# A change to a kernel

A Trainium2 kernel in raw Bass. Each change is traced through the code before it is run; then its result is given, and at the end why.

## The inputs

From the reference program:

~~~python
kernel_name = 'mk_conv_preact_d1_conv_nchw128_r2_94fca1'
~~~

The reference program's inputs, by name, type and shape:

~~~text
x: float32 [4, 64, 128, 128]
L0_conv_w_qkv: float32 [192, 64]
L0_conv_b_qkv: float32 [192]
L0_conv_w_dw: float32 [192, 1, 3, 3]
L0_conv_b_dw: float32 [192]
L0_conv_temperature: float32 [4, 1, 1]
L0_conv_w_mlp: float32 [64, 64]
L0_conv_b_mlp: float32 [64]
L0_conv_w_proj: float32 [64, 64]
L0_conv_b_proj: float32 [64]
~~~

## The kernel

This version passes the check below.

~~~python
from contextlib import ExitStack
import numpy as np
import concourse.bass as bass
from concourse import mybir
ALU = mybir.AluOpType
ACT = mybir.ActivationFunctionType
F32 = mybir.dt.float32
AX_X = mybir.AxisListType.X
B, C, H, W = 4, 64, 128, 128
HEADS, WS = 4, 8
HW = WS * WS
QKV = 3 * C
P = 2 * C
PAIRS = B // 2
TAPS = 9
EPS = 1e-5
BAND = 2 * WS
BANDS = H // BAND
CHUNKS = PAIRS * BANDS
COLS = W // WS
HALF = C // 2
NW = 4 * COLS
BATCH = 4
BATCHES = COLS // BATCH
STEPS = CHUNKS * BATCHES
PATCH = WS + 2
NPATCH = PATCH * PATCH
EDGES = 9
K = NPATCH + EDGES
FIXED = 3
WIDE = 2 * BATCH
STAT_ROWS = 512 // W
STATS = H // STAT_ROWS
SPLIT = 16
EDGE_CHUNKS = (1, BANDS - 1, BANDS, BANDS + 1, CHUNKS - 1)
NEG = -3.0e38
TAP_ROWS = 32
PX = 4
def units():
    order = [("build", n) for n in range(HW // PX)] + [("mean", 0), ("var", 0)]
    order += [("mix", 0, g) for g in range(COLS)] + [("dw", 0, v) for v in range(3 * HALF // SPLIT)]
    for i in range(STEPS):
        order += fillers(i)
    return {name: at for at, name in enumerate(order)}
def fillers(i):
    n, a = i // BATCHES + 1, i % BATCHES
    if n == CHUNKS:
        return []
    if a < 2:
        fill = [("mix", n, g) for g in range(8 * a, 8 * a + 8)]
    else:
        fill = [("dw", n, v) for v in range(3 * (a - 2), 3 * (a - 2) + 3)]
    if (n, a) == (BANDS - 1, 1):
        fill += [("mean", 1)]
    if (n, a) == (BANDS - 1, 2):
        fill += [("var", 1)]
    return fill
def build(nc, x, taps, hot, edges, weights, out):
    with ExitStack() as ctx:
        def sb(name, shape, dt=F32):
            return ctx.enter_context(nc.sbuf_tensor(name, shape, dt))
        def psum(name, shape):
            return ctx.enter_context(nc.psum_tensor(name, shape, F32))
        def sem(name):
            return ctx.enter_context(nc.semaphore(name))
        z = sb("z", [P, QKV, NW])
        dw = sb("dw", [P, QKV, HW])
        qkv = sb("qkv", [P, 2, 3, NW, HALF])
        staged = sb("staged", [P, 2, BAND, W])
        T = sb("T", [P, BAND + 2, W + 2])
        patches = sb("patches", [P, 2, COLS, NPATCH])
        seen = sb("seen", [P, 2, BAND // 2, W])
        scores = sb("scores", [P, WIDE, C])
        probs_t = sb("probs_t", [P, WIDE, C])
        v_t = sb("v_t", [P, BATCH * P])
        gate = sb("gate", [P, BATCH * P])
        mixed = sb("mixed", [P, 2, WS, BATCH * WS])
        neg_max = sb("neg_max", [P, WIDE])
        total = sb("total", [P, WIDE])
        inv_total = sb("inv_total", [P, WIDE])
        stats = sb("stats", [P, STATS, 6])
        mean_var = sb("mean_var", [P, 2])
        small = sb("small", [P, 8])
        zeros = sb("zeros", [P, 2 * (BAND + 2)])
        norm = sb("norm", [P, PAIRS, 2])
        sizes = (P, P, P, 2 * P, QKV, C, HW, 1)
        consts = sb("consts", [P, sum(sizes)])
        at = [sum(sizes[:n]) for n in range(len(sizes) + 1)]
        ident, group_mean, mlp, proj, w1, other_head, b_mlp, b_proj = (
            consts[:, at[n]:at[n + 1]] for n in range(len(sizes)))
        tap_w = sb("tap_w", [P, 3, QKV])
        hot_b = z[0:TAP_ROWS].rearrange("p c w -> p (c w)")[:, 0:HW * K].rearrange("p (x k) -> p x k", k=K)
        loaded = qkv[:].rearrange("p a k w c -> p (a k w c)").rearrange("p (r w) -> p r w", w=W)
        first = [loaded[:, n * BAND:(n + 1) * BAND] for n in range(6)] + [staged[:, n] for n in range(2)]
        work = [psum("work0", [P, 2, 512]), psum("work1", [P, 2, 512])]
        gate_ps = psum("gate_ps", [P, 512])
        turn_ps = psum("turn_ps", [P, 512])
        score_ps = psum("score_ps", [P, 2, 512])
        x_in = [sem(f"x_in{n}") for n in range(BANDS)]
        consts_in = sem("consts_in")
        taps_in = sem("taps_in")
        edges_in = sem("edges_in")
        t_in = sem("t_in")
        seen_in = [sem("seen_in0"), sem("seen_in1")]
        staged_in = [sem("staged_in0"), sem("staged_in1")]
        stored = [sem("stored0"), sem("stored1")]
        zeroed = sem("zeroed")
        taps_ready = sem("taps_ready")
        full = [sem("full0"), sem("full1")]
        free = [sem("free0"), sem("free1")]
        chain = sem("chain")
        first_copied = sem("first_copied")
        aggregated = sem("aggregated")
        centred = sem("centred")
        deviated = sem("deviated")
        seen_done = sem("seen_done")
        patches_ready = sem("patches_ready")
        gate_done = sem("gate_done")
        scores_done = sem("scores_done")
        v_t_done = sem("v_t_done")
        mix_done = sem("mix_done")
        proj_done = sem("proj_done")
        masked = sem("masked")
        max_ready = sem("max_ready")
        shifted = sem("shifted")
        exp_ready = sem("exp_ready")
        total_ready = sem("total_ready")
        inv_ready = sem("inv_ready")
        probs_ready = sem("probs_ready")
        probs_t_ready = sem("probs_t_ready")
        v_t_ready = sem("v_t_ready")
        gate_biased = sem("gate_biased")
        gate_ready = sem("gate_ready")
        table_loaded = sem("table_loaded")
        mixed_ready = sem("mixed_ready")
        out_ready = sem("out_ready")
        number = units()
        halves = x.rearrange("(j b) c h w -> j (b c) h w", j=PAIRS)
        bands = out.rearrange("(j b) c h w -> j (b c) h w", j=PAIRS)
        def wait_full(engine, unit):
            engine.wait_ge(full[number[unit] % 2], number[unit] // 2 + 1)
        def wait_free(engine, unit):
            engine.wait_ge(free[number[unit] % 2], number[unit] // 2 + 1)
        def buffer(unit):
            return number[unit] % 2
        def band_rows(n):
            top = (n % BANDS) * BAND - 1
            return max(top, 0), min(top + BAND + 2, H), max(-top, 0)
        def evacuate_mix(engine, copy, n, g):
            unit = ("mix", n, g)
            wait_full(engine, unit)
            copy(z[0:NPATCH, :, 4 * g:4 * g + 4].rearrange("p c (b t) -> p c b t", t=2),
                 work[buffer(unit)][0:NPATCH, :, 0:2 * QKV].rearrange("p t (b c) -> p c b t", b=2)
                 ).then_inc(free[buffer(unit)], 1)
        def evacuate_dw(engine, copy, n, v):
            unit = ("dw", n, v)
            if n > 1:
                engine.wait_ge(v_t_done, (n - 1) * BATCHES)
            wait_full(engine, unit)
            kind, at = kind_of(v)
            copy(qkv[:, n % 2, kind, :, at:at + SPLIT],
                 work[buffer(unit)][:].rearrange("p a (c w) -> p w (a c)", w=NW)
                 ).then_inc(free[buffer(unit)], 1)
        def kind_of(v):
            return (2, 0, 1)[v // (HALF // SPLIT)], v % (HALF // SPLIT) * SPLIT
        block = ctx.enter_context(nc.Block())
        @block.sync
        def _(sp):
            def load_t(n):
                sp.wait_ge(patches_ready, n)
                lo, hi, to = band_rows(n)
                sp.dma_start(T[:, to:to + hi - lo, 1:1 + W], halves[n // BANDS, :, lo:hi, :]).then_inc(t_in, 16)
            def prefill(n):
                if n < 2:
                    sp.wait_ge(seen_done, 2 * BANDS)
                else:
                    sp.wait_ge(stored[n % 2], (n // 2) * 16)
                rows = slice((n % BANDS) * BAND, (n % BANDS + 1) * BAND)
                sp.dma_start(staged[:, n % 2], halves[n // BANDS, :, rows, :]).then_inc(staged_in[n % 2], 16)
            def load_seen(h):
                if h >= 2:
                    sp.wait_ge(seen_done, 2 * BANDS + h - 1)
                rows = slice(h * (BAND // 2), (h + 1) * (BAND // 2))
                sp.dma_start(seen[:, h % 2], halves[1, :, rows, :]).then_inc(seen_in[h % 2], 16)
            def mark_edges(n):
                wait_full(sp, ("dw", n - 1, 5))
                which = 0 if n % BANDS == 0 else 2 if n % BANDS == BANDS - 1 else 1
                sp.dma_start(z[NPATCH + FIXED:K].rearrange("p c w -> p (c w)"),
                             edges[which, FIXED:]).then_inc(edges_in, 16)
            def store(n):
                sp.wait_ge(out_ready, (n + 1) * BATCHES)
                rows = slice((n % BANDS) * BAND, (n % BANDS + 1) * BAND)
                sp.dma_start(bands[n // BANDS, :, rows, :], staged[:, n % 2]).then_inc(stored[n % 2], 16)
            for n in range(BANDS):
                sp.dma_start(first[n], halves[0, :, n * BAND:(n + 1) * BAND, :]).then_inc(x_in[n], 16)
            prefill(0)
            prefill(1)
            load_t(1)
            load_seen(0)
            load_seen(1)
            for n in range(CHUNKS):
                if n + 1 in EDGE_CHUNKS:
                    mark_edges(n + 1)
                if n < 4:
                    load_seen(4 * n + 2)
                if n:
                    store(n - 1)
                    if n + 1 < CHUNKS:
                        prefill(n + 1)
                if n < 4:
                    load_seen(4 * n + 3)
                if n + 2 < CHUNKS:
                    load_t(n + 2)
                if n < 3:
                    load_seen(4 * n + 4)
                    load_seen(4 * n + 5)
            last = CHUNKS - 1
            for a in range(BATCHES):
                sp.wait_ge(out_ready, last * BATCHES + a + 1)
                columns = slice(a * BATCH * WS, (a + 1) * BATCH * WS)
                sp.dma_start(bands[PAIRS - 1, :, H - BAND:H, columns],
                             staged[:, last % 2, :, columns]).then_inc(stored[last % 2], 16)
            sp.wait_ge(stored[0], 16 * (CHUNKS // 2))
            sp.wait_ge(stored[1], 16 * (CHUNKS // 2 - 1 + BATCHES))
        @block.gpsimd
        def _(pool):
            nc.gpsimd.memset(zeros[:], 0.0).then_inc(zeroed, 1)
        @block.scalar
        def _(act):
            act.dma_start(tap_w[0:TAP_ROWS], taps).then_inc(taps_in, 16)
            act.dma_start(hot_b, hot).then_inc(taps_in, 16)
            act.dma_start(consts[:], weights).then_inc(consts_in, 16)
            act.dma_start(z[NPATCH:K].rearrange("p c w -> p (c w)"), edges[0]).then_inc(edges_in, 16)
            def copy(to, of):
                return nc.scalar.activation(to, of, ACT.Copy)
            def evacuate_build(n):
                unit = ("build", n)
                wait_full(act, unit)
                copy(dw[0:K, :, n * PX:(n + 1) * PX].rearrange("p c (a x) -> p a x c", a=2),
                     work[buffer(unit)][0:K, :, 0:2 * QKV].rearrange("p a (x c) -> p a x c", x=2)
                     ).then_inc(free[buffer(unit)], 1)
            def deviation(pair):
                wait_free(act, ("var", pair))
                nc.scalar.activation(small[:, 3:4], small[:, 2:3], ACT.Sqrt).then_inc(deviated, 1)
            def exponent(i):
                act.wait_ge(shifted, i + 1)
                nc.scalar.activation(scores[:], scores[:], ACT.Exp).then_inc(exp_ready, 1)
            def v_up(i):
                act.wait_ge(v_t_done, i + 1)
                if i:
                    act.wait_ge(mix_done, i)
                nc.scalar.activation(v_t[:], turn_ps[:], ACT.Copy).then_inc(v_t_ready, 1)
            def gelu(i):
                act.wait_ge(gate_biased, i + 1)
                nc.scalar.activation(gate[:], gate[:], ACT.Gelu).then_inc(gate_ready, 1)
                if i:
                    act.wait_ge(table_loaded, i)
                nc.scalar.activation(small[:, 7:8], zeros[:, 0:1], ACT.Exp).then_inc(table_loaded, 1)
            for n in range(HW // PX):
                evacuate_build(n)
            act.wait_ge(x_in[0], 16)
            act.wait_ge(x_in[1], 16)
            copy(T[:, 1:, 1:1 + W], loaded[:, 0:BAND + 1]).then_inc(first_copied, 1)
            deviation(0)
            act.wait_ge(zeroed, 1)
            for g in range(0, COLS, 2):
                evacuate_mix(act, copy, 0, g)
            for v in range(0, 6, 2):
                evacuate_dw(act, copy, 0, v)
            for i in range(STEPS):
                n, a = i // BATCHES + 1, i % BATCHES
                more = n < CHUNKS
                if more and a < 2:
                    evacuate_mix(act, copy, n, 8 * a)
                    evacuate_mix(act, copy, n, 8 * a + 1)
                if more and a >= 2:
                    evacuate_dw(act, copy, n, 3 * a - 6)
                exponent(i)
                if more and a < 2:
                    evacuate_mix(act, copy, n, 8 * a + 2)
                    evacuate_mix(act, copy, n, 8 * a + 3)
                if more and a >= 2:
                    evacuate_dw(act, copy, n, 3 * a - 5)
                v_up(i)
                if more and a < 2:
                    evacuate_mix(act, copy, n, 8 * a + 4)
                if (n, a) == (BANDS - 1, 3):
                    deviation(1)
                gelu(i)
        @block.vector
        def _(dve):
            links = [0]
            def copy(to, of):
                return nc.vector.tensor_copy(to, of)
            def link(ins):
                links[0] += 1
                ins.then_inc(chain, 1)
                dve.wait_ge(chain, links[0])
            def aggregate(pair):
                dve.wait_ge(seen_done, 2 * BANDS * (pair + 1))
                nc.vector.bn_aggr(mean_var[:], stats[:].rearrange("p n k -> p (n k)")).then_inc(aggregated, 1)
            def centre(pair):
                unit = ("mean", pair)
                wait_full(dve, unit)
                mean = norm[:, pair, 0:1]
                nc.vector.tensor_copy(mean, work[buffer(unit)][:, 0, 0:1]).then_inc(free[buffer(unit)], 1)
                wait_free(dve, unit)
                link(nc.vector.tensor_tensor(small[:, 0:1], mean_var[:, 0:1], mean, ALU.subtract))
                nc.vector.scalar_tensor_tensor(small[:, 1:2], small[:, 0:1], small[:, 0:1], mean_var[:, 1:2],
                                               op0=ALU.mult, op1=ALU.add).then_inc(centred, 1)
            def variance(pair):
                unit = ("var", pair)
                wait_full(dve, unit)
                nc.vector.tensor_scalar(small[:, 2:3], work[buffer(unit)][:, 0, 0:1], EPS, None,
                                        ALU.add).then_inc(free[buffer(unit)], 1)
            def normaliser(pair):
                dve.wait_ge(deviated, pair + 1)
                link(nc.vector.reciprocal(small[:, 4:5], small[:, 3:4]))
                link(nc.vector.scalar_tensor_tensor(small[:, 5:6], small[:, 4:5], small[:, 4:5], small[:, 2:3],
                                                    op0=ALU.mult, op1=ALU.mult))
                link(nc.vector.tensor_scalar(small[:, 5:6], small[:, 5:6], -0.5, 1.5, ALU.mult, ALU.add))
                link(nc.vector.tensor_tensor(norm[:, pair, 1:2], small[:, 4:5], small[:, 5:6], ALU.mult))
            def pad(edge, pair):
                size = edge.shape[1] * edge.shape[2]
                over = zeros[:, 0:size] if size <= 2 * (BAND + 2) else zeros[:, 0:1].to_broadcast([P, size])
                over = over.rearrange("p (r c) -> p r c", r=edge.shape[1])
                link(nc.vector.tensor_scalar(edge, over, norm[:, pair, 0:1], None, ALU.add))
            def normalise(n):
                pair, band = n // BANDS, n % BANDS
                if n:
                    dve.wait_ge(t_in, n * 16)
                else:
                    dve.wait_ge(zeroed, 1)
                    dve.wait_ge(first_copied, 1)
                if band == 0:
                    pad(T[:, :, 0:W + 2:W + 1], pair)
                    pad(T[:, 0:1, :], pair)
                if band == BANDS - 1:
                    pad(T[:, BAND + 1:, :], pair)
                if n:
                    wait_full(dve, ("mix", n - 1, COLS - 1))
                for b in range(2):
                    rows = T[:, b * WS:b * WS + PATCH, :]
                    line = rows.ap[1][0]
                    windows = bass.AP(rows.tensor, rows.offset, [rows.ap[0], [WS, COLS], [line, PATCH], [1, PATCH]])
                    last = nc.vector.tensor_scalar(patches[:, b].rearrange("p w (r c) -> p w r c", r=PATCH), windows,
                                                   norm[:, pair, 0:1], norm[:, pair, 1:2], ALU.subtract, ALU.mult)
                last.then_inc(patches_ready, 1)
            def look(h):
                dve.wait_ge(seen_in[h % 2], (h // 2 + 1) * 16)
                for r in range(2):
                    last = nc.vector.bn_stats(stats[:, 2 * h + r], seen[:, h % 2, 4 * r:4 * r + 4])
                last.then_inc(seen_done, 1)
            def mix(i):
                dve.wait_ge(mix_done, i + 1)
                dve.wait_ge(gate_ready, i + 1)
                if i:
                    dve.wait_ge(proj_done, i)
                for h in range(2):
                    last = nc.vector.tensor_tensor(
                        mixed[:, h].rearrange("p r (g c) -> p g r c", g=BATCH),
                        turn_ps[:].rearrange("p (g h r c) -> p h g r c", g=BATCH, h=2, c=WS)[:, h],
                        gate[:].rearrange("p (g h r c) -> p h g r c", g=BATCH, h=2, c=WS)[:, h], ALU.mult)
                last.then_inc(mixed_ready, 1)
            def scores_up(i):
                dve.wait_ge(scores_done, i + 1)
                if i:
                    dve.wait_ge(probs_t_ready, i)
                over = [P, 2, BATCH, C]
                nc.vector.tensor_tensor(scores[:].rearrange("p (h g) d -> p h g d", h=2),
                                        score_ps[:, :, 0:BATCH * C].rearrange("p h (g d) -> p h g d", d=C),
                                        other_head.unsqueeze(1).unsqueeze(1).to_broadcast(over),
                                        ALU.add).then_inc(masked, 1)
                dve.wait_ge(masked, i + 1)
                nc.vector.tensor_reduce(neg_max[:], scores[:], AX_X, ALU.max, negate=True).then_inc(max_ready, 1)
                dve.wait_ge(max_ready, i + 1)
                nc.vector.tensor_tensor(scores[:], scores[:], neg_max[:].unsqueeze(2).to_broadcast([P, WIDE, C]),
                                        ALU.add).then_inc(shifted, 1)
            def gate_up(i):
                dve.wait_ge(gate_done, i + 1)
                if i:
                    dve.wait_ge(mixed_ready, i)
                nc.vector.tensor_tensor(
                    gate[:].rearrange("p (w y) -> p w y", y=HW), gate_ps[:].rearrange("p (w y) -> p w y", y=HW),
                    b_mlp.unsqueeze(1).to_broadcast([P, WIDE, HW]), ALU.add).then_inc(gate_biased, 1)
            def divide(i):
                dve.wait_ge(exp_ready, i + 1)
                nc.vector.tensor_reduce(total[:], scores[:], AX_X, ALU.add).then_inc(total_ready, 1)
                dve.wait_ge(total_ready, i + 1)
                nc.vector.reciprocal(inv_total[:], total[:]).then_inc(inv_ready, 1)
                dve.wait_ge(inv_ready, i + 1)
                nc.vector.tensor_tensor(scores[:], scores[:], inv_total[:].unsqueeze(2).to_broadcast([P, WIDE, C]),
                                        ALU.mult).then_inc(probs_ready, 1)
            def turn(i):
                dve.wait_ge(probs_ready, i + 1)
                if i:
                    dve.wait_ge(mix_done, i)
                nc.vector.transpose(probs_t[:].rearrange("p w d -> p (w d)"),
                                    scores[:].rearrange("p w d -> p (w d)")).then_inc(probs_t_ready, 1)
            def residual(i):
                n, a = i // BATCHES, i % BATCHES
                dve.wait_ge(proj_done, i + 1)
                dve.wait_ge(staged_in[n % 2], (n // 2 + 1) * 16)
                to = staged[:, n % 2, :, a * BATCH * WS:(a + 1) * BATCH * WS]
                for b in range(2):
                    half = to[:, b * WS:(b + 1) * WS]
                    last = nc.vector.scalar_tensor_tensor(
                        half, score_ps[:, b, BATCH * C:].rearrange("p (r c) -> p r c", r=WS),
                        b_proj, half, op0=ALU.add, op1=ALU.add)
                last.then_inc(out_ready, 1)
            dve.wait_ge(taps_in, 16 * 2)
            wide = tap_w[0:TAP_ROWS]
            nc.vector.tensor_tensor(wide[:, 0], wide[:, 0], wide[:, 1], ALU.mult).then_inc(taps_ready, 1)
            dve.wait_ge(taps_ready, 1)
            nc.vector.tensor_tensor(wide[:, 0], wide[:, 0], wide[:, 2], ALU.mult).then_inc(taps_ready, 1)
            for n in range(BANDS):
                dve.wait_ge(x_in[n], 16)
                for r in range(BAND // STAT_ROWS):
                    last = nc.vector.bn_stats(stats[:, n * (BAND // STAT_ROWS) + r],
                                              first[n][:, r * STAT_ROWS:(r + 1) * STAT_ROWS])
                last.then_inc(seen_done, 2)
            dve.wait_ge(consts_in, 16)
            aggregate(0)
            centre(0)
            variance(0)
            normaliser(0)
            normalise(0)
            for g in range(1, COLS, 2):
                evacuate_mix(dve, copy, 0, g)
            normalise(1)
            for v in range(1, 6, 2):
                evacuate_dw(dve, copy, 0, v)
            for i in range(STEPS):
                n, a = i // BATCHES + 1, i % BATCHES
                if i:
                    mix(i - 1)
                if (n, a) == (BANDS - 1, 2):
                    centre(1)
                if (n, a) == (BANDS - 1, 3):
                    variance(1)
                scores_up(i)
                gate_up(i)
                divide(i)
                turn(i)
                if n < CHUNKS and a >= 2:
                    evacuate_dw(dve, copy, n, 3 * a - 4)
                if i:
                    residual(i - 1)
                if i < 2 * BANDS:
                    look(i)
                if i == 2 * BANDS:
                    aggregate(1)
                if (n, a) == (BANDS - 1, 3):
                    normaliser(1)
                if a == 3 and n + 1 < CHUNKS:
                    normalise(n + 1)
                if n < CHUNKS and a < 2:
                    for g in range(8 * a + 5, 8 * a + 8):
                        evacuate_mix(dve, copy, n, g)
            mix(STEPS - 1)
            residual(STEPS - 1)
        @block.tensor
        def _(pe):
            def take(unit):
                if number[unit] > 1:
                    pe.wait_ge(free[buffer(unit)], number[unit] // 2)
                return work[buffer(unit)]
            def build_dw(n):
                unit = ("build", n)
                to = take(unit)
                for m in range(PX):
                    last = nc.tensor.matmul(to[0:K, m // 2, m % 2 * QKV:(m % 2 + 1) * QKV], hot_b[:, n * PX + m, :],
                                            tap_w[0:TAP_ROWS, 0], start=True, stop=True)
                last.then_inc(full[buffer(unit)], 1)
            def group_mean_of(pair):
                unit = ("mean", pair)
                to = take(unit)
                pe.wait_ge(aggregated, pair + 1)
                nc.tensor.matmul(to[:, 0, 0:1], group_mean, mean_var[:, 0:1], start=True,
                                 stop=True).then_inc(full[buffer(unit)], 1)
            def group_var_of(pair):
                unit = ("var", pair)
                to = take(unit)
                pe.wait_ge(centred, pair + 1)
                nc.tensor.matmul(to[:, 0, 0:1], group_mean, small[:, 1:2], start=True,
                                 stop=True).then_inc(full[buffer(unit)], 1)
            def mix_channels(n, g):
                unit = ("mix", n, g)
                to = take(unit)
                if g == 0:
                    pe.wait_ge(patches_ready, n + 1)
                for b in range(2):
                    for t in range(2):
                        image = slice(t * C, (t + 1) * C)
                        last = nc.tensor.matmul(
                            to[0:NPATCH, t, b * QKV:(b + 1) * QKV],
                            patches[image, b, g], w1[image],
                            start=True, stop=True)
                last.then_inc(full[buffer(unit)], 1)
            def depthwise(n, v):
                unit = ("dw", n, v)
                to = take(unit)
                if v == 0:
                    wait_free(pe, ("build", HW // PX - 2))
                    wait_free(pe, ("build", HW // PX - 1))
                    wait_free(pe, ("mix", n, COLS - 2))
                    wait_free(pe, ("mix", n, COLS - 1))
                    pe.wait_ge(edges_in, 16 * (1 + sum(n >= m for m in EDGE_CHUNKS)))
                kind, at = kind_of(v)
                for m in range(SPLIT):
                    for h in range(2):
                        c = kind * C + h * HALF + at + m
                        last = nc.tensor.matmul(to[h * HW:(h + 1) * HW, m // 8, m % 8 * NW:(m % 8 + 1) * NW],
                                                dw[0:K, c, :], z[0:K, c, :], start=True, stop=True)
                last.then_inc(full[buffer(unit)], 1)
            def fill(units):
                for unit in units:
                    if unit[0] == "mix":
                        mix_channels(*unit[1:])
                    elif unit[0] == "dw":
                        depthwise(*unit[1:])
                    elif unit[0] == "mean":
                        group_mean_of(unit[1])
                    else:
                        group_var_of(unit[1])
            def qkv_of(n):
                wait_free(pe, ("dw", n, 4))
                wait_free(pe, ("dw", n, 5))
            def windows(i, g):
                at = 4 * (i % BATCHES * BATCH + g)
                return qkv[:, i // BATCHES % 2, :, at:at + 4].rearrange("p k w c -> p k (w c)")
            def score(i):
                if i:
                    pe.wait_ge(masked, i)
                if i > 1:
                    pe.wait_ge(out_ready, i - 1)
                for g in range(BATCH):
                    q, k = windows(i, g)[:, 0], windows(i, g)[:, 1]
                    for b in range(2):
                        pair = slice(b * C, (b + 1) * C)
                        for h in range(2):
                            rows = slice(h * HW, (h + 1) * HW)
                            last = nc.tensor.matmul(score_ps[pair, h, g * C:(g + 1) * C], q[rows, pair], k[rows, pair],
                                                    start=True, stop=True)
                last.then_inc(scores_done, 1)
            def gates(i):
                if i:
                    pe.wait_ge(gate_biased, i)
                for g in range(BATCH):
                    last = nc.tensor.matmul(gate_ps[:, g * P:(g + 1) * P], windows(i, g)[:, 2], mlp,
                                            start=True, stop=True)
                last.then_inc(gate_done, 1)
            def turn_v(i):
                if i:
                    pe.wait_ge(mixed_ready, i)
                for g in range(BATCH):
                    last = nc.tensor.transpose(turn_ps[:, g * P:(g + 1) * P], windows(i, g)[:, 2], ident)
                last.then_inc(v_t_done, 1)
            def apply_probs(i):
                pe.wait_ge(v_t_ready, i + 1)
                pe.wait_ge(probs_t_ready, i + 1)
                for g in range(BATCH):
                    for h in range(2):
                        at = slice((2 * g + h) * HW, (2 * g + h + 1) * HW)
                        for b in range(2):
                            rows = slice(b * C, (b + 1) * C)
                            last = nc.tensor.matmul(turn_ps[rows, at], probs_t[rows, h * BATCH + g, :], v_t[rows, at],
                                                    start=True, stop=True)
                last.then_inc(mix_done, 1)
            def project(i):
                pe.wait_ge(mixed_ready, i + 1)
                pe.wait_ge(masked, min(i + 2, STEPS))
                if i:
                    pe.wait_ge(out_ready, i)
                for h in range(2):
                    for b in range(2):
                        rows = slice(b * C, (b + 1) * C)
                        last = nc.tensor.matmul(score_ps[:, b, BATCH * C:], proj[rows, h * P:(h + 1) * P],
                                                mixed[rows, h].rearrange("p r c -> p (r c)"),
                                                start=(h == 0), stop=(h == 1))
                last.then_inc(proj_done, 1)
            pe.wait_ge(taps_in, 16 * 2)
            pe.wait_ge(taps_ready, 2)
            for n in range(HW // PX):
                build_dw(n)
            pe.wait_ge(consts_in, 16)
            group_mean_of(0)
            group_var_of(0)
            for g in range(COLS):
                mix_channels(0, g)
            for v in range(6):
                depthwise(0, v)
            for i in range(STEPS):
                units_now = fillers(i)
                cut = (2, 4, 6) if i % BATCHES < 2 else (1, 3, 3)
                if i % BATCHES == 0:
                    qkv_of(i // BATCHES)
                    gates(i)
                score(i)
                fill(units_now[:cut[0]])
                if i % BATCHES:
                    gates(i)
                fill(units_now[cut[0]:cut[1]])
                if i:
                    project(i - 1)
                turn_v(i)
                fill(units_now[cut[1]:cut[2]])
                apply_probs(i)
                fill(units_now[cut[2]:])
            project(STEPS - 1)
_ORDER = ("x", "taps", "hot", "edges", "weights")
def _hot():
    hot = np.zeros((TAP_ROWS, HW, K), np.float32)
    for y in range(WS):
        for x in range(WS):
            at = hot[:, y * WS + x]
            for tap in range(TAPS):
                dy, dx = divmod(tap, 3)
                at[tap, (y + dy) * PATCH + x + dx] = 1
                left, right = x == 0 and dx == 0, x == WS - 1 and dx == 2
                top, bottom = y == 0 and dy == 0, y == WS - 1 and dy == 2
                at[TAPS + tap, NPATCH:] = (1, -left, -right, -top, -bottom, top and left, top and right,
                                           bottom and left, bottom and right)
            at[2 * TAPS, NPATCH] = 1
    return hot.reshape(TAP_ROWS, HW * K)
def _edges():
    w = np.arange(NW)
    g, b = w // 4, w // 2 % 2
    rows = []
    for at in range(3):
        left, right = g == 0, g == COLS - 1
        top, bottom = (b == 0) & (at == 0), (b == 1) & (at == 2)
        rows.append(np.stack([w >= 0, left, right, top, bottom, top & left, top & right, bottom & left,
                              bottom & right]))
    return np.repeat(np.stack(rows)[:, :, None].astype(np.float32), QKV, 2).reshape(3, EDGES, QKV * NW)
def _other_head():
    head = np.arange(P) % C // (C // HEADS)
    return np.where(head[:, None] == head[None, :C], 0.0, NEG).astype(np.float32)
def kernel(x, L0_conv_w_qkv, L0_conv_b_qkv, L0_conv_w_dw, L0_conv_b_dw, L0_conv_temperature, L0_conv_w_mlp,
           L0_conv_b_mlp, L0_conv_w_proj, L0_conv_b_proj):
    import concourse.bacc as _bacc
    from concourse.bass_utils import run_bass_kernel_spmd as _run
    def two(a):
        z = np.zeros_like(a)
        return np.concatenate([np.concatenate([a, z], 1), np.concatenate([z, a], 1)], 0)
    def everywhere(row):
        return np.broadcast_to(row, (P, row.size))
    w_qkv, w_dw = np.asarray(L0_conv_w_qkv), np.asarray(L0_conv_w_dw).reshape(QKV, TAPS)
    b_qkv, b_dw = np.asarray(L0_conv_b_qkv), np.asarray(L0_conv_b_dw)
    f = w_qkv.dtype
    none = np.zeros((TAP_ROWS - 2 * TAPS - 1, QKV), f)
    ones = np.ones((TAPS, QKV), f)
    per_head = np.repeat(np.asarray(L0_conv_temperature).reshape(HEADS), C // HEADS)
    temper = np.concatenate([per_head, np.ones(2 * C, f)])
    chan = np.arange(P)
    group = (0.5 * (chan[:, None] // 2 == chan[None, :] // 2)).astype(f)
    w_proj = np.asarray(L0_conv_w_proj)
    halves = [two(w_proj[:, h * HALF:(h + 1) * HALF].T) for h in range(2)]
    arrays = {
        "x": np.asarray(x),
        "taps": np.concatenate([
            np.concatenate([w_dw.T, w_dw.T, b_dw[None], none]),
            np.concatenate([ones, np.broadcast_to(b_qkv, (TAPS, QKV)), ones[:1], none]),
            np.broadcast_to(temper, (TAP_ROWS, QKV))], 1),
        "hot": _hot(),
        "edges": _edges(),
        "weights": np.concatenate([
            np.eye(P, dtype=f), group, two(np.asarray(L0_conv_w_mlp).T),
            *(np.concatenate([h, h]) for h in halves), np.concatenate([w_qkv.T] * 2), _other_head(),
            everywhere(np.asarray(L0_conv_b_mlp)), np.concatenate([np.asarray(L0_conv_b_proj)] * 2).reshape(P, 1)], 1),
    }
    nc = _bacc.Bacc("TRN2", target_bir_lowering=False, num_devices=1)
    given, args = {}, []
    for name in _ORDER:
        a = np.ascontiguousarray(arrays[name])
        given[f"in_{name}"] = a
        args.append(nc.dram_tensor(f"in_{name}", a.shape, mybir.dt.from_np(a.dtype), kind="ExternalInput").ap())
    args.append(nc.dram_tensor("out_y", (B, C, H, W), F32, kind="ExternalOutput").ap())
    build(nc, *args)
    return _run(nc, [given], core_ids=[0]).results[0]["out_y"]
~~~

## The check

Each version is built for the chip and then run in the instruction-level simulator with its race detector on. The run must end, and the outputs must be finite and agree with the reference within bounds. A version can fail by a data race, a semaphore race, a deadlock, NaN or inf, wrong values, a read of memory that it has not written, or a refusal by the build. The simulator fills memory that was never written with NaN and refuses most reads of bytes that still belong to an earlier tile.

## Change 1, to the kernel above

~~~diff
--- before.py
+++ after.py
@@ -83,18 +83,19 @@
         small = sb("small", [P, 8])
         zeros = sb("zeros", [P, 2 * (BAND + 2)])
         norm = sb("norm", [P, PAIRS, 2])
-        sizes = (P, P, P, 2 * P, QKV, C, HW, 1)
+        sizes = (P, 2 * HW, 2 * P, QKV, C, HW, 1)
         consts = sb("consts", [P, sum(sizes)])
         at = [sum(sizes[:n]) for n in range(len(sizes) + 1)]
-        ident, group_mean, mlp, proj, w1, other_head, b_mlp, b_proj = (
+        group_mean, mlp_one, proj, w1, other_head, b_mlp, b_proj = (
             consts[:, at[n]:at[n + 1]] for n in range(len(sizes)))
         tap_w = sb("tap_w", [P, 3, QKV])
         hot_b = z[0:TAP_ROWS].rearrange("p c w -> p (c w)")[:, 0:HW * K].rearrange("p (x k) -> p x k", k=K)
         loaded = qkv[:].rearrange("p a k w c -> p (a k w c)").rearrange("p (r w) -> p r w", w=W)
         first = [loaded[:, n * BAND:(n + 1) * BAND] for n in range(6)] + [staged[:, n] for n in range(2)]
         work = [psum("work0", [P, 2, 512]), psum("work1", [P, 2, 512])]
-        gate_ps = psum("gate_ps", [P, 512])
-        turn_ps = psum("turn_ps", [P, 512])
+        both_ps = psum("both_ps", [P, 2, 512])
+        by_head = both_ps[:].rearrange("p h (g k) -> p h g k", g=BATCH)
+        mix_ps = both_ps[:, 0]
         score_ps = psum("score_ps", [P, 2, 512])
         x_in = [sem(f"x_in{n}") for n in range(BANDS)]
         consts_in = sem("consts_in")
@@ -115,9 +116,8 @@
         deviated = sem("deviated")
         seen_done = sem("seen_done")
         patches_ready = sem("patches_ready")
-        gate_done = sem("gate_done")
         scores_done = sem("scores_done")
-        v_t_done = sem("v_t_done")
+        both_done = sem("both_done")
         mix_done = sem("mix_done")
         proj_done = sem("proj_done")
         masked = sem("masked")
@@ -155,7 +155,7 @@
         def evacuate_dw(engine, copy, n, v):
             unit = ("dw", n, v)
             if n > 1:
-                engine.wait_ge(v_t_done, (n - 1) * BATCHES)
+                engine.wait_ge(both_done, (n - 1) * BATCHES)
             wait_full(engine, unit)
             kind, at = kind_of(v)
             copy(qkv[:, n % 2, kind, :, at:at + SPLIT],
@@ -246,10 +246,11 @@
                 act.wait_ge(shifted, i + 1)
                 nc.scalar.activation(scores[:], scores[:], ACT.Exp).then_inc(exp_ready, 1)
             def v_up(i):
-                act.wait_ge(v_t_done, i + 1)
+                act.wait_ge(both_done, i + 1)
                 if i:
                     act.wait_ge(mix_done, i)
-                nc.scalar.activation(v_t[:], turn_ps[:], ACT.Copy).then_inc(v_t_ready, 1)
+                nc.scalar.activation(v_t[:].rearrange("p (g h x) -> p h g x", g=BATCH, h=2), by_head[:, :, :, HW:],
+                                     ACT.Copy).then_inc(v_t_ready, 1)
             def gelu(i):
                 act.wait_ge(gate_biased, i + 1)
                 nc.scalar.activation(gate[:], gate[:], ACT.Gelu).then_inc(gate_ready, 1)
@@ -276,17 +277,20 @@
                 if more and a >= 2:
                     evacuate_dw(act, copy, n, 3 * a - 6)
                 exponent(i)
+                v_up(i)
+                if a >= 2:
+                    gelu(i)
                 if more and a < 2:
                     evacuate_mix(act, copy, n, 8 * a + 2)
                     evacuate_mix(act, copy, n, 8 * a + 3)
                 if more and a >= 2:
                     evacuate_dw(act, copy, n, 3 * a - 5)
-                v_up(i)
                 if more and a < 2:
                     evacuate_mix(act, copy, n, 8 * a + 4)
                 if (n, a) == (BANDS - 1, 3):
                     deviation(1)
-                gelu(i)
+                if a < 2:
+                    gelu(i)
         @block.vector
         def _(dve):
             links = [0]
@@ -359,7 +363,7 @@
                 for h in range(2):
                     last = nc.vector.tensor_tensor(
                         mixed[:, h].rearrange("p r (g c) -> p g r c", g=BATCH),
-                        turn_ps[:].rearrange("p (g h r c) -> p h g r c", g=BATCH, h=2, c=WS)[:, h],
+                        mix_ps.rearrange("p (g h r c) -> p h g r c", g=BATCH, h=2, c=WS)[:, h],
                         gate[:].rearrange("p (g h r c) -> p h g r c", g=BATCH, h=2, c=WS)[:, h], ALU.mult)
                 last.then_inc(mixed_ready, 1)
             def scores_up(i):
@@ -377,12 +381,12 @@
                 nc.vector.tensor_tensor(scores[:], scores[:], neg_max[:].unsqueeze(2).to_broadcast([P, WIDE, C]),
                                         ALU.add).then_inc(shifted, 1)
             def gate_up(i):
-                dve.wait_ge(gate_done, i + 1)
+                dve.wait_ge(both_done, i + 1)
                 if i:
                     dve.wait_ge(mixed_ready, i)
                 nc.vector.tensor_tensor(
-                    gate[:].rearrange("p (w y) -> p w y", y=HW), gate_ps[:].rearrange("p (w y) -> p w y", y=HW),
-                    b_mlp.unsqueeze(1).to_broadcast([P, WIDE, HW]), ALU.add).then_inc(gate_biased, 1)
+                    gate[:].rearrange("p (g h y) -> p h g y", g=BATCH, h=2), by_head[:, :, :, 0:HW],
+                    b_mlp.unsqueeze(1).unsqueeze(1).to_broadcast([P, 2, BATCH, HW]), ALU.add).then_inc(gate_biased, 1)
             def divide(i):
                 dve.wait_ge(exp_ready, i + 1)
                 nc.vector.tensor_reduce(total[:], scores[:], AX_X, ALU.add).then_inc(total_ready, 1)
@@ -543,28 +547,25 @@
                             last = nc.tensor.matmul(score_ps[pair, h, g * C:(g + 1) * C], q[rows, pair], k[rows, pair],
                                                     start=True, stop=True)
                 last.then_inc(scores_done, 1)
-            def gates(i):
-                if i:
-                    pe.wait_ge(gate_biased, i)
-                for g in range(BATCH):
-                    last = nc.tensor.matmul(gate_ps[:, g * P:(g + 1) * P], windows(i, g)[:, 2], mlp,
-                                            start=True, stop=True)
-                last.then_inc(gate_done, 1)
-            def turn_v(i):
+            def gates_and_turn(i):
                 if i:
                     pe.wait_ge(mixed_ready, i)
                 for g in range(BATCH):
-                    last = nc.tensor.transpose(turn_ps[:, g * P:(g + 1) * P], windows(i, g)[:, 2], ident)
-                last.then_inc(v_t_done, 1)
+                    for h in range(2):
+                        rows = slice(h * HW, (h + 1) * HW)
+                        last = nc.tensor.matmul(both_ps[:, h, g * 2 * HW:(g + 1) * 2 * HW], windows(i, g)[rows, 2],
+                                                mlp_one[rows], start=True, stop=True)
+                last.then_inc(both_done, 1)
             def apply_probs(i):
                 pe.wait_ge(v_t_ready, i + 1)
+                pe.wait_ge(gate_biased, i + 1)
                 pe.wait_ge(probs_t_ready, i + 1)
                 for g in range(BATCH):
                     for h in range(2):
                         at = slice((2 * g + h) * HW, (2 * g + h + 1) * HW)
                         for b in range(2):
                             rows = slice(b * C, (b + 1) * C)
-                            last = nc.tensor.matmul(turn_ps[rows, at], probs_t[rows, h * BATCH + g, :], v_t[rows, at],
+                            last = nc.tensor.matmul(mix_ps[rows, at], probs_t[rows, h * BATCH + g, :], v_t[rows, at],
                                                     start=True, stop=True)
                 last.then_inc(mix_done, 1)
             def project(i):
@@ -595,15 +596,12 @@
                 cut = (2, 4, 6) if i % BATCHES < 2 else (1, 3, 3)
                 if i % BATCHES == 0:
                     qkv_of(i // BATCHES)
-                    gates(i)
                 score(i)
                 fill(units_now[:cut[0]])
-                if i % BATCHES:
-                    gates(i)
+                gates_and_turn(i)
                 fill(units_now[cut[0]:cut[1]])
                 if i:
                     project(i - 1)
-                turn_v(i)
                 fill(units_now[cut[1]:cut[2]])
                 apply_probs(i)
                 fill(units_now[cut[2]:])
@@ -665,7 +663,7 @@
         "hot": _hot(),
         "edges": _edges(),
         "weights": np.concatenate([
-            np.eye(P, dtype=f), group, two(np.asarray(L0_conv_w_mlp).T),
+            group, np.concatenate([np.concatenate([np.asarray(L0_conv_w_mlp).T, np.eye(HW, dtype=f)], 1)] * 2),
             *(np.concatenate([h, h]) for h in halves), np.concatenate([w_qkv.T] * 2), _other_head(),
             everywhere(np.asarray(L0_conv_b_mlp)), np.concatenate([np.asarray(L0_conv_b_proj)] * 2).reshape(P, 1)], 1),
     }
~~~

### Trace

1. The hunks in order.
 - Constants: `ident` and `mlp` go, `mlp_one` (128 columns) comes, and `sizes` changes.
 - PSUM: `gate_ps` and `turn_ps` (one bank each) become `both_ps` [P, 2, 512] with views `by_head` and `mix_ps`.
 - Semaphores: `gate_done` and `v_t_done` become `both_done`. `evacuate_dw` waits on `both_done`.
 - `v_up` reads `by_head[:, :, :, HW:]` into a permuted `v_t`.
 - The ScalarE loop moves `v_up` up, and `gelu` too when a >= 2.
 - `mix` reads `mix_ps`. `gate_up` reads `by_head[:, :, :, 0:HW]`.
 - `gates` and `turn_v` become `gates_and_turn`. `apply_probs` gains a `gate_biased` wait and writes `mix_ps`.
 - The PE loop issues the joint routine after the first fill.
 - The host packs `[w_mlp.T | eye]` twice down the rows.

2. Constant layout. `sizes` is 128, 128, 256, 192, 64, 64, 1, which totals 833. The host concatenates group (128), `[64x64 | 64x64]` stacked twice (128x128), two 128-wide proj blocks, w1 (192), head mask (64), b_mlp (64), b_proj (1): 833 in the same order. Every offset agrees. `consts` shrinks, and PSUM stays at 2+2+2+2 = 8 banks. No use of `ident`, `mlp`, `gate_ps`, `turn_ps`, `gate_done` or `v_t_done` remains in the changed code.

3. Arithmetic of the new matmul. `windows(i, g)[rows, 2]` is 64 partitions by 128 columns, and `mlp_one[rows]` is 64 by 128, so the output is [128, 128] into `both_ps[:, h, g*128:(g+1)*128]`. Columns 0..63 hold V for channel half h times `w_mlp.T`. The old `two(...)` was block diagonal, so its half-h columns used the same 64 rows. Columns 64..127 hold the transpose of those rows. `v_t` through `"p (g h x) -> p h g x"` puts (g, h, x) at 128g+64h+x, exactly the `at` of `apply_probs`. `gate` is mapped likewise. For g=3, h=1 both land at 448..511. Values agree.

4. Operand legality. Each output is 128 fp32 columns within one bank. K=64 with M=128 is the form `project` has (`proj[rows, h*P:(h+1)*P]`), starting at partitions 0 and 64. ScalarE and VectorE may both read PSUM; their outputs go to SBUF. `gate_up` has one PSUM tensor input, with `b_mlp` in SBUF. Its broadcast [P,2,4,64] has three free dims, as has the `other_head` operand of `scores_up`.

5. Row tiles. The Trainium skill's PSUM page says writes from different row tiles must not meet in one bank and quadrant. Channel half 0 uses rows 0..63 into bank 0, and channel half 1 uses rows 64..127 into bank 1, so they never meet. `apply_probs` puts row tile b into output rows b, which are different quadrants. Every group here has `start=True, stop=True`, and disjoint columns or different quadrants. Clearing written-bits in the bank leaves data intact, so nothing accumulated is lost.

6. Could `apply_probs(i)` overwrite bank 0 before its readers end? `mix_ps` covers all 512 columns of bank 0, both gate and V halves. PE waits `v_t_ready >= i+1` (ScalarE read both banks) and `gate_biased >= i+1` (VectorE read both banks). At i=0 both need 1; at i=31 both need 32. The added wait is necessary and present.

7. Could `gates_and_turn(i)` overwrite too early? It waits `mixed_ready >= i`, so `mix(i-1)` has read `mix_ps`. Bank 1's readers of step i-1 were already awaited by PE in `apply_probs(i-1)`. At i=0 nothing earlier used the banks. Both banks close.

8. SBUF hazards. `v_up(i)` rewrites `v_t` after `mix_done >= i`. `gate_up(i)` rewrites `gate` after `mixed_ready >= i`. `gelu(i)` still waits `gate_biased`, and `mix(i)` waits `gate_ready`. For qkv, `evacuate_dw` of chunk n waits `both_done >= 4(n-1)`: chunk 2 needs 4, meaning steps 0..3 have finished reading V. `score(3)` precedes `gates_and_turn(3)` on PE, and the TensorE page says matmuls complete in program order, so q and k reads are finished as well.

9. Deadlock, first trip i=0 (n=1, a=0). PE: score, mix 0 and 1, `gates_and_turn(0)`, mix 2 and 3, mix 4 and 5, `apply_probs(0)`, mix 6 and 7. ScalarE: evacuates 0 and 1, exponent, `v_up` (needs `both_done` 1), then 2, 3, 4, gelu. Mix 2 and 3 need 0 and 1 freed: ScalarE does that first. Mix 4 and 5 need 2 and 3 freed: after `v_up`, whose producer is already past. VectorE: `scores_up`, `gate_up`, divide, turn, then evacuates 5, 6, 7. Unit 6 needs 4 freed, by ScalarE; unit 7 needs 5 freed, by VectorE. `apply_probs(0)` needs `gate_biased` 1, which precedes those evacuations. No cycle.

10. Middle trip i=2 (a=2). PE: score, dw 0, `gates_and_turn(2)` with `mixed_ready` 2, dw 1 and 2, `project(1)`, `apply_probs(2)`. `mixed_ready` 2 needs `gelu(1)`, reached in ScalarE step 1 after mix 12; PE made that before `apply_probs(1)`. ScalarE: dw 0, exponent, `v_up`, early `gelu(2)` on `gate_biased` 3, then dw 1. PE's dw 2 waits for dw 0 freed, not dw 1. VectorE's `gate_up(2)` needs only `both_done` 3. No cycle.

11. Trips (7,2) and (7,3), i=26 and 27. dw 1 waits for the mean unit's free, by `centre(1)` right after `mix(25)`. At i=27 dw 4 waits for the var unit's free, by `variance(1)` before `scores_up(27)`. `deviation(1)` follows dw 4's evacuation, and `normaliser(1)` follows residual. The early gelu needs only `gate_up(27)`. Last trip i=63 has no fillers; gelu runs early, then `mix(63)`, `project(63)`, `residual(63)`. All drain.

12. Two readers of one bank. `v_up(i)` on ScalarE and `gate_up(i)` on VectorE both start from `both_done >= i+1` and both read banks 0 and 1 on all partitions. `v_up` follows `exponent(i)`, which waits only for `shifted`, issued just before `gate_up`; nothing orders the two reads. Their bytes are disjoint (columns 64..127 against 0..63) and neither writes PSUM. The PSUM page warns that ScalarE-read against VectorE-read on one bank and quadrant raises `PSUM_COLLISION` on silicon. That is a real hazard of the change on hardware. The check here runs in a simulator whose race detector looks for unordered accesses; two reads of disjoint bytes give no read-write or write-write pair. Whether its bank-conflict rule counts reads against reads is not shown, so this stays open as the main risk.

13. Weighing. Layout, values, reuse, evacuation order and waits all close. The riskiest new write is `mix_ps` over gate data in bank 0, closed by `pe.wait_ge(gate_biased, i + 1)`. The one remaining fault candidate is the concurrent read of `both_ps` by two engines, which would end as a bank conflict if counted. The forecast is a pass, with that reservation.

Verdict before the run: it passes the check (chance of passing: 66 in 100).

### Result

The version failed with a data race.

~~~text
PsumBankConflict: PSUM bank conflict (core 0): Activation READ(both_ps) and the earlier DVE READ(both_ps) both use PSUM bank 4, partitions 0-31, and nothing orders them: the earlier instruction is DVE instruction #64 and engine Activation is only synchronized with DVE instructions through #63.
Prior Instruction I-1430 : DVE TensorTensor wait:S[both_done]>=1 out=[dt.float32@gate_set:[[512, 128], [64, 2], [128, 4], [1, 64]]] in=[dt.float32@both_ps_set:[[1024, 128], [128, 8], [1, 64]], dt.float32@consts_set+768:[[833, 128], [0, 2], [0, 4], [1, 64]]] op=AluOpType.add  update:S[gate_biased]++1
Current Instruction I-278 : ACT Activation wait:S[both_done]>=1 out=[dt.float32@v_t_set:[[512, 128], [64, 2], [128, 4], [1, 64]]] in=[dt.float32@both_ps_set+64:[[1024, 128], [128, 8], [1, 64]], 0, 1, 0] func=ActivationFunctionType.Copy  update:S[v_t_ready]++1
~~~

## Trying a fix

Step 12 found this fault. The message's Activation READ(both_ps) is `v_up`, its DVE READ(both_ps) is `gate_up` (instruction #64); both wait only for `both_done>=1` and meet in bank 4, partitions 0-31. One wait must order them; `v_up` can await `gate_biased`.

~~~diff
--- before.py
+++ after.py
@@ -248,4 +248,5 @@
             def v_up(i):
                 act.wait_ge(both_done, i + 1)
+                act.wait_ge(gate_biased, i + 1)
                 if i:
                     act.wait_ge(mix_done, i)
~~~

`v_up(i)` now starts after `gate_up(i)` has read both banks, and `apply_probs(i)` still waits for both reads. The new risk is a cycle: `gate_up(i)` precedes `divide(i)`, and all that it needs from ScalarE comes before `exponent(i)`, so none forms. At i=26 `centre(1)` needs only the mean unit, filled in step 25. A further conflict that the first one hid would be the main remaining risk. Chance of passing: 90 in 100.

The patched version passed the check.

The run confirms that the added wait ends the bank conflict and that no cycle, semaphore race or wrong value was behind it; the patched version was not run on a chip. It cures the fault. It gives up the overlap of the two reads, and nothing else of the change. The wait on `both_done` just above is now implied, as are the `gate_biased` waits in `gelu` and `apply_probs`. No other place needs mending.

## Why change 1 failed

The deciding rule is the Trainium skill's PSUM page's: two engines on one bank and quadrant must be ordered, reads against reads and disjoint columns included. Before the change `gate_ps` and `turn_ps` were separate one-bank tensors, so these reads never shared a bank. The page measured such reads raising `PSUM_COLLISION` and returning wrong data, so results on a chip would be at risk whenever they overlap.

The trace in hindsight. Step 12 found the pair, the shared banks and the missing order, and cited the PSUM warning, but then discounted it: "two reads of disjoint bytes give no read-write or write-write pair". It leaned on a byte-overlap rule for the checker. The PSUM page names reads against reads and disjoint columns, and with `act.wait_ge(both_done, i + 1)` against `dve.wait_ge(both_done, i + 1)` that was enough to forecast a failure.

Step 13 rightly names the concurrent read as the one remaining fault candidate, but repeats the error by forecasting a pass. Step 7's "Both banks close" holds only for write against read. Its claim that the waits all close is false for the same pair. Step 6 calls the added wait in `apply_probs` necessary, but `probs_t_ready` at `i + 1` already implies it: VectorE is a strict FIFO and runs `turn(i)` after `gate_up(i)`. Steps 2 and 8 hold.

To carry over. When a change packs two PSUM results into one bank, list every engine that reads or writes that bank and find what orders each pair of accesses by different engines that share a 32-partition quadrant, two readers of disjoint columns included.
